# A change to a kernel

A Trainium2 kernel in Tile. Each change is traced through the code before it is run; then its result is given, and at the end why.

## The inputs

The reference program's inputs, by name, type and shape:

~~~text
x: float32 [8, 2048, 64]
adj: float32 [2048, 2048]
L0_gnn_H: float32 [2048, 64]
L0_gnn_W: float32 [64, 64]
L0_gnn_W_ind: float32 [64, 64]
L0_gnn_a_node: float32 [64]
L0_gnn_a_gn: float32 [64]
L0_gnn_a_ge: float32 [64]
L0_gnn_fcW: float32 [64, 128]
L0_gnn_fcb: float32 [128]
L0_gnn_av: float32 [128]
L1_gnn_W: float32 [64, 64]
L2_gnn_node_embeddings: float32 [2048, 16]
L2_gnn_weights_pool: float32 [16, 4, 64, 64]
L2_gnn_bias_pool: float32 [16, 64]
L3_gnn_intervention_value: float32 [1, 64]
L3_gnn_W1: float32 [64, 128]
L3_gnn_b1: float32 [64]
L3_gnn_W2: float32 [64, 64]
L3_gnn_b2: float32 [64]
~~~

## The kernel

This version passes the check below. Parts that the changes do not touch are left out, as marked.

~~~python
from contextlib import ExitStack
import concourse.bass as bass
import concourse.tile as tile
from concourse import mybir
from concourse.masks import make_identity, make_upper_triangular
from concourse._compat import with_exitstack
F32 = mybir.dt.float32
F32R = mybir.dt.float32r
BF16 = mybir.dt.bfloat16
I32 = mybir.dt.int32
U32 = mybir.dt.uint32
U8 = mybir.dt.uint8
AF = mybir.ActivationFunctionType
ALU = mybir.AluOpType
AX = mybir.AxisListType
PSUM = bass.MemoryType.PSUM
# ... lines 17 to 23 left out
SUM_LIMIT = 75.0
# ... lines 25 to 49 left out
):
    nc = tc.nc
    B, N, F = out.shape
    E = h_nt.shape[2]
    D = emb.shape[1]
    P = 128
    NT = N // P
    NP = B // 2
    C = 512
    NCH = N // C
    JT = C // P
    BF = B * F
    assert 2 * F == P and 2 * E == P and B == 8 and N % C == 0 and BF == C
    const = ctx.enter_context(tc.tile_pool(name="const", bufs=1))
    dram = ctx.enter_context(tc.tile_pool(name="dram", bufs=1, space=DRAM))
    adj_pool = ctx.enter_context(tc.tile_pool(name="adj", bufs=1, side="right"))
# ... lines 66 to 113 left out
    def split(pool, src, tag, bufs, shape, eng=nc.vector, pin=False):
        hi = pool.tile(shape, F32R, tag=f"{tag}h", name=f"{tag}h", bufs=bufs)
        lo = pool.tile(shape, F32R, tag=f"{tag}l", name=f"{tag}l", bufs=bufs)
        kept = tc.keep_in_program_order if pin else lambda i: i
        kept(nc.scalar.copy(hi, src))
        kept(eng.tensor_tensor(lo, src, hi.bitcast(F32) if eng is nc.gpsimd else hi, ALU.subtract))
        return hi, lo
    def mm(*args, **kw):
        tc.keep_in_program_order(nc.tensor.matmul(*args, **kw))
# ... lines 123 to 132 left out
    dinv = const.tile([P, NT], F32, name="dinv")
# ... lines 134 to 139 left out
    wrong = const.tile([P, 7], F32, name="wrong")
    nc.vector.memset(wrong, 0.0)
    va_scope = ExitStack()
    va = va_scope.enter_context(tc.tile_pool(name="va", bufs=1))
# ... lines 144 to 148 left out
    def staged(name):
        return va.tile([P, JT, P], F32, tag="x", name=name, bufs=2)
    def load_adj(t, g):
        tc.keep_in_program_order(nc.gpsimd.dma_start(adj[t][g], adj_t[t * P:(t + 1) * P, cols(g, N // 2)]))
    def adj_c(t, c):
        return adj[t][c // 2][:, cols(c % 2)]
# ... lines 155 to 165 left out
    x1_hbm = [dram.tile([P, NT, P], F32, name=f"x1_hbm{p}") for p in range(NP)]
# ... lines 167 to 182 left out
    LEND, LENT = 7, 8
    def column_halves(a):
        return [a[:, cols(g, N // 2)] for g in range(2)]
    def lent_tiles():
        tiles = []
        for i in range(2):
            more = adj_pool.tile([P, LENT // 2, N], F32R, tag=f"more{i}", name="adj_more")
# ... lines 190 to 204 left out
        slot = hy.tile([P, P], BF16, tag="slot", name="slot", bufs=2)
# ... lines 206 to 224 left out
    def later(n, f):
        pending.append([n, f])
    soon = []
    def after(n, f, *more):
        soon.append([n, lambda: (f(), after(*more) if more else None)])
    def tick():
        for e in pending + soon:
            e[0] -= 1
        while pending and pending[0][0] <= 0:
            pending.pop(0)[1]()
        for e in [e for e in soon if e[0] <= 0]:
            soon.remove(e)
            e[1]()
    places = {}
    xc, part = {}, {}
# ... lines 240 to 244 left out
        part[c] = split(va, xc.pop((p, c)), f"v{c}", 1, [P, JT, P], nc.gpsimd, p == 0)
    def products():
        deg1 = hy.tile([P, NT], F32, name="deg1")
        def degrees(g):
            du = pph.tile([P, 2, C], F32, tag="ph", name=f"du{g}", bufs=2)
# ... lines 250 to 282 left out
                row = va.tile([P, C], F32, tag="ut", name="inv", bufs=2)
# ... lines 284 to 287 left out
        for p in range(NP):
            for g in range(2):
                own = (2 * g, 2 * g + 1)
                ug = pph.tile([P, 2, C], F32, tag="ph", name="ug", bufs=2)
# ... lines 292 to 315 left out
                for c in own:
                    ut = va.tile([P, C], F32, tag="ut", name="ut", bufs=2)
# ... lines 318 to 322 left out
    def fill(n):
        for _ in range(n):
            if next(filler, None) == "wait":
                tick()
# ... lines 327 to 331 left out
    pph = ph_scope.enter_context(tc.tile_pool(name="ph", bufs=1, space=PSUM))
    with tc.tile_pool(name="pa_ps", bufs=1, space=PSUM) as pps:
# ... lines 334 to 336 left out
        xs = xs_scope.enter_context(tc.tile_pool(name="xs", bufs=1, side="right"))
# ... lines 338 to 422 left out
        pcm = pph.tile([P, 2, C], F32, tag="ph", name="pcm", bufs=2)
# ... lines 424 to 432 left out
        slot = pa.tile([P, NT, E], BF16, name="slot")
        nc.vector.tensor_tensor(slot, pcm, m_n, ALU.mult)
        def place():
# ... lines 436 to 440 left out
            wide = [P, NT, NT]
# ... lines 442 to 473 left out
        for t in range(NT):
            ph = pph.tile([P, 2, C], F32, tag="ph", name="ph", bufs=2)
# ... lines 476 to 542 left out
        filler = products()
# ... lines 544 to 604 left out
    mp0 = mix_scope.enter_context(tc.tile_pool(name="mix0", bufs=1, side="right"))
    with ExitStack() as pb_scope:
        pps = pb_scope.enter_context(tc.tile_pool(name="pb_ps", bufs=1, space=PSUM))
# ... lines 608 to 610 left out
        def begin(t):
            k = tiles.index(t)
            for ahead in tiles[k + 2:k + 4]:
                fetch_rows(ahead)
            hrow = hrows.pop(t)
            both = split(hrp, hrow[:, 0:BF], "hr", 2, [P, BF], nc.vector if t == 0 else nc.gpsimd, t == 0)
            ohs = one_hot.pop(t)
            S = len(ohs)
            ps = pps.tile([P, 12, 2, B], F32, tag="ps", name="ps", bufs=1)
            for s, o in enumerate(ohs):
                mm(ps[:, s].rearrange("p i b -> p (i b)"), lhsT=o, rhs=ts2, start=True, stop=True)
            R = pl.tile([P, 13, B], F32, tag="R", name="R", bufs=2)
            co = pl.tile([P, 12, B], F32, tag="co", name="co", bufs=2)
            def ratios():
                hold(nc.vector.tensor_tensor(
                    R[:, 0:S], ps[:, 0:S, 0, :], hrow[:, None, BF:BF + 8].to_broadcast([P, S, B]), ALU.add
                ))
                hold(nc.vector.tensor_reduce(
                    R[:, S], ps[:, 0:S, 1, :].rearrange("p s b -> p b s"), AX.X, ALU.add
                ))
                hold(nc.vector.reciprocal(R[:, 0:S + 1], R[:, 0:S + 1]))
                hold(nc.vector.tensor_tensor(
                    co[:, 0:S], ps[:, 0:S, 1, :], R[:, S:S + 1, :].to_broadcast([P, S, B]), ALU.mult
                ))
            return S, both, ohs, R, co, ratios
        tiles = [*range(NT - 2), NT - 1, NT - 2]
        now = begin(0)
        now[-1]()
        slots(tiles[1], pps, "mm", 3)
# ... lines 640 to 652 left out
        for k, t in enumerate(tiles):
            S, both, ohs, R, co, _ = now
            acc = pl.tile([P, B, F], F32, tag="acc", name="acc", bufs=2)
            for s in range(S):
                pz = pps.tile([P, C], F32, tag="mm", name="pz", bufs=3)
# ... lines 658 to 667 left out
                    slots(tiles[k + 2], pps, "mm", 3)
# ... lines 669 to 685 left out
    lp = lp_scope.enter_context(tc.tile_pool(name="l1", bufs=1))
    mp = mix_scope.enter_context(tc.tile_pool(name="mix", bufs=1, side="right"))
    lps_scope = ExitStack()
    lps = lps_scope.enter_context(tc.tile_pool(name="l1_ps", bufs=1, space=PSUM))
# ... lines 690 to 695 left out
    nc.vector.scalar_tensor_tensor(bp, w1_m[0:D].to_broadcast([D, F]), -1.0 / F, bp, op0=ALU.mult, op1=ALU.add)
    def wide(c):
        return slice(c * JT, (c + 1) * JT)
    uts, invs, gts, gns, inds, tts, rs = {}, {}, {}, {}, {}, {}, {}
    xn, done, stored, due = [], [0] * NP, set(), set()
    pin = tc.keep_in_program_order
    def normalized(pool, r, dst, centred, then):
# ... lines 703 to 710 left out
        def square():
            if not centred:
                pin(nc.vector.tensor_reduce(mean, r, AX.X, ALU.add))
# ... lines 714 to 717 left out
        def power():
            pin(nc.vector.tensor_reduce(var, squares, AX.X, ALU.add))
            pin(nc.vector.tensor_scalar(vare, var, 1.0 / F, EPS, op0=ALU.mult, op1=ALU.add))
            pin(nc.gpsimd.tensor_tensor(rstd, vare, neg_half[:, :groups], ALU.pow))
        def scale():
            pin(nc.vector.tensor_tensor(dst, src, rstd[:, :, None].to_broadcast(wide_r), ALU.mult))
            then()
        return square, 5, power, 9, scale
# ... lines 726 to 729 left out
            uts[i] = mp0.tile([P, C], F32, tag="ut0", name="ut0", bufs=2)
            nc.sync.dma_start(uts[i], u0_hbm[p][:, cols(c)])
            invs[i] = mp0.tile([P, C], F32, tag="inv0", name="inv0", bufs=2)
            nc.sync.dma_start(invs[i], inv_hbm[:, cols(c)])
    def mix_ind(i):
        pi = lps.tile([P, C], F32, tag="mm", name="pi", bufs=4)
        mm(pi, lhsT=bd_ind, rhs=uts.pop(i), start=True, stop=True)
        inds[i] = mp.tile([P, C], F32, tag="ind", name="ind", bufs=3)
        inv = invs.pop(i)
        after(3, lambda: pin(nc.vector.tensor_tensor(inds[i], pi, inv, ALU.mult)))
    def mix_g(i):
        p, c = divmod(i, NCH)
        gn = mp.tile([P, JT, P], F32, tag="gn", name="gn", bufs=2)
        nc.sync.dma_start(
            gn, gs_hbm.rearrange("(p t) f -> p t f", t=NT)[:, wide(c), p * P:(p + 1) * P]
        )
        gns[i] = gn
        pg = lps.tile([P, C], F32, tag="mm", name="pg", bufs=4)
# ... lines 748 to 750 left out
        pin(nc.scalar.activation(gts[i], pg, AF.Identity, bias=-1.0))
# ... lines 752 to 755 left out
    def mix_scores(i):
        t1 = []
        for src in (inds[i], gts[i]):
            for b in range(2):
                s = slice(b * F, (b + 1) * F)
                pf = lps.tile([P, C], F32, tag="mm", name="pf", bufs=4)
                mm(pf, lhsT=fc2[s, :], rhs=src[s, :], start=True, stop=True)
                t1.append(mp.tile([P, C], F32, tag="t1", name="t1", bufs=4))
                pin(nc.scalar.activation(t1[-1], pf, AF.Tanh, bias=fcb_col))
        tts[i] = t1[0:2]
        def differences():
            for b in range(2):
# ... lines 768 to 773 stand in the diff
        pd = lps.tile([P, C], F32, tag="mm", name="pd", bufs=4)
        for b in range(2):
            mm(pd[b * F:(b + 1) * F, :], lhsT=av2, rhs=tts[i][b], start=True, stop=True)
        th = mp.tile([P, C], F32, tag="th", name="th", bufs=1)
        pin(nc.scalar.activation(th, pd, AF.Tanh, scale=0.5))
        after(4, lambda: pin(
            nc.vector.scalar_tensor_tensor(inds[i], th, 1.0, inds[i], op0=ALU.add, op1=ALU.mult)
        ))
    def mix_end(i):
        p, c = divmod(i, NCH)
        r = rs.pop(i)
        pt = lps.tile([P, C], F32, tag="mm", name="pt", bufs=4)
        for j in range(JT):
            transpose(pt[:, cols(j, P)], inds[i][:, cols(j, P)])
        def end():
            nc.sync.dma_start(x1_hbm[p][:, wide(c), :], r)
            mix_x(i + 2)
            stored.add((p, c))
            if p == 0:
                first_parts(c, mixed)
            elif (p, c) in due:
                l1_parts(p, c)
        def add_up():
            pin(nc.vector.scalar_tensor_tensor(
                r, pt.rearrange("p (t f) -> p t f", f=P), 0.5, r, op0=ALU.mult, op1=ALU.add
            ))
        after(3, add_up, 0, *normalized(mp, r, r, False, end))
    def l1_parts(p, c):
# ... lines 802 to 826 stand in the diff
            done[p] += 1
            load_xn()
        dst = xn[p][:, wide(c), :] if p == NP - 1 else r
        after(4, add_up, 6, *normalized(lp, r, dst, True, end))
    room = []
    def load_xn():
        for p in range(NP - 1):
            if room and done[p] == NCH:
# ... lines 835 to 863 stand in the diff
            yield from layer1(p)
    remaining = filler
    filler = all_pairs()
    mix_load(0)
    mix_load(1)
    fill(24)
    mix_ind(0)
    fill(28)
    mix_g(0)
    mix_x(0)
# ... lines 874 to 893 stand in the diff
    mix_scope.close()
    xnp = ctx.enter_context(tc.tile_pool(name="xnp", bufs=1, side="right"))
    xn += [xnp.tile([P, NT, P], F32, tag=f"xn{p}", name=f"xn{p}") for p in range(NP)]
    def flat_x(name):
        return staged(name).rearrange("p t f -> p (t f)")
    ap_scope = ExitStack()
    ap_ = ap_scope.enter_context(tc.tile_pool(name="apt", bufs=1))
    el = ap_.tile([P, N], F32R, name="el")
    er = {}
    def make_er(c, et):
        er[c] = ap_.tile([P, C], F32R, tag="er", name="er", bufs=2)
        nc.scalar.copy(er[c], et)
# ... lines 906 to 909 left out
    ets = [load_emb(c, xn[NP - 1][:, wide(c), :].rearrange("p t f -> p (t f)")) for c in range(NCH)]
    def make_el(c):
        et = ets[c]
        nc.scalar.copy(el[:, cols(c)], et)
        for r in (slice(32, 64), slice(96, 128)):
            nc.vector.tensor_tensor(el[r, cols(c)], et[r, :], el[r, cols(c)], ALU.subtract)
        if c == 0:
            make_er(0, et)
        pb = lps.tile([P, JT, F], F32, tag="mm", name="pb", bufs=4)
        for j in range(JT):
            mm(pb[:, j, :], lhsT=et[0:D, cols(j, P)], rhs=bp, start=True, stop=True)
# ... lines 921 to 940 stand in the diff
    def x_parts(p, c):
        x_part[c] = split(va, xn[p][:, wide(c), :], f"v{c}", 1, [P, JT, P], nc.gpsimd, pin=True)
    accs, raws = {}, {}
    def apt_tile(c, t):
        s = lps.tile([P, C], F32, tag="mm", name="s", bufs=4)
        mm(s, lhsT=el[:, cols(t, P)], rhs=er[c], start=True, stop=True)
        pt = va.tile([P, C], F32, tag=("v0h", "v0l", "v1h", "v1l")[t % 4], name="pt", bufs=1)
        nc.scalar.activation(pt, s, AF.Exp)
        nc.vector.tensor_scalar(pt, pt, 1.0, None, op0=ALU.max)
        if t == 0:
            accs[c] = lp.tile([P, C], F32, tag="r", name="acc", bufs=2) if c else va.tile([P, C], F32, tag="v2h", name="acc", bufs=1)
# ... lines 952 to 955 left out
    def apt_end(c):
        sums = lps.tile([P, C], F32, tag="mm", name="sums", bufs=4)
        mm(sums, lhsT=ones, rhs=accs.pop(c), start=True, stop=True)
        rinv = lp.tile([P, C], F32, tag="ln_c", name="rinv", bufs=1)
        nc.vector.reciprocal(rinv, sums)
        for p in range(NP):
            raw = raws.pop((c, p))
# ... lines 963 to 966 left out
    for i, (c, t) in enumerate(order_ct):
        ahead += [apt_tile(*ct) for ct in order_ct[i + 2:i + 3]]
        pt = ahead.pop(0)
        if t == 0:
            ug = [pph.tile([P, 2, C], F32, tag="ph", name="ua", bufs=2) for _ in range(2)]
        for p in range(NP):
            mm(ug[p // 2][:, p % 2, :], lhsT=xn[p][:, t, :], rhs=pt, start=t == 0, stop=t == NT - 1)
            tick()
            tick()
            if t == NT - 1 and p % 2:
                for q in (p - 1, p):
                    raws[c, q] = flat_x("raw") if q < 2 else va.tile([P, C], F32, tag="ut", name="raw", bufs=2)
                    if q % 2:
                        nc.vector.tensor_copy(raws[c, q], ug[p // 2][:, q % 2, :])
                    else:
                        nc.scalar.copy(raws[c, q], ug[p // 2][:, q % 2, :])
# ... lines 983 to 991 left out
    later(8, lambda: apt_end(NCH - 1))
    for k in (0, 1):
        x_parts(0, k)
    def out_t(hbm, c, src, eng):
        ut = va.tile([P, C], F32, tag="ut", name="ut", bufs=2)
        if eng is nc.scalar:
            pin(nc.scalar.copy(ut, src))
        else:
            pin(nc.vector.tensor_copy(ut, src))
        nc.sync.dma_start(hbm[:, cols(c)], ut)
        return ut
    def natural(c, ut):
        pn = lps.tile([P, JT, P], F32, tag="mm", name="pn", bufs=4)
        for j in range(JT):
            transpose(pn[:, j, :], ut[:, cols(j, P)])
        x_part[c] = split(va, pn, f"v{c}", 1, [P, JT, P], pin=True)
    def turned_x(p, c):
        pt = lps.tile([P, C], F32, tag="mm", name="pt", bufs=4)
# ... lines 1010 to 1013 left out
        nc.sync.dma_start(bias[:, :, 0, :], bias_hbm[:, wide(c), :])
        x4 = xn[p][:, wide(c), :].rearrange("p t (b f) -> p t b f", f=F)
        pin(nc.gpsimd.tensor_tensor(x4, x4, bias.to_broadcast([P, JT, 2, F]), ALU.add))
        nc.sync.dma_start(xb_hbm[p, :, wide(c), :], xn[p][:, wide(c), :])
    aside = []
    def supports():
        for p in range(NP):
            for k, hbm in ((1, u1_hbm), (2, u2_hbm)):
                chunks = [2, 3, 0, 1] if p == 0 and k == 1 else [*range(NCH)]
# ... lines 1023 to 1028 stand in the diff
                            for i in range(2):
                                for c in own:
                                    mm(
                                        ug[:, c % 2, :], lhsT=x_part[q][i][:, t % JT, :], rhs=adj_c(t, c),
                                        start=t == chunks[0] * JT and i == 0,
                                        stop=t == chunks[-1] * JT + JT - 1 and i == 1,
# ... lines 1035 to 1040 stand in the diff
                            turned_x(p, q)
                        if k == 1 and g == 1 and q in uts:
                            natural(q, uts.pop(q))
                        if k == 2 and g == 1 and p + 1 < NP:
                            x_parts(p + 1, q)
                    for c in own:
                        ut = out_t(hbm[p], c, ug[:, c % 2, :], nc.scalar)
                        if k == 1 and g == 0:
                            uts[c] = ut
                        elif k == 1:
                            later(6 + 8 * (c % 2), lambda c=c, ut=ut: natural(c, ut))
# ... lines 1052 to 1058 stand in the diff
    lp_scope.close()
    l2_scope = ExitStack()
    l2 = l2_scope.enter_context(tc.tile_pool(name="l2", bufs=1))
    bd_v = on_diagonal(l2.tile([P, P], F32, name="bd_v"), w31_t[0:F, :])
    bd_e = on_diagonal(l2.tile([P, P], F32, name="bd_e"), w31_t[F:2 * F, :])
# ... lines 1064 to 1071 left out
    Q = 256
    UNITS = 2 * N // Q
    O4 = F // 4
    marks = l2.tile([P, 12], F32, name="marks")
    own4, odd16, odd32, flip = marks[:, 0:4], marks[:, 4:6], marks[:, 6:8], marks[:, 8:9]
    pin(nc.vector.tensor_reduce(own4, ident.rearrange("p (k m) -> p m k", m=4), AX.X, ALU.add))
    pin(nc.vector.tensor_reduce(odd16, ident.rearrange("p (k h i) -> p h k i", h=2, i=16), AX.XY, ALU.add))
    pin(nc.vector.tensor_reduce(odd32, ident.rearrange("p (k h i) -> p h k i", h=2, i=32), AX.XY, ALU.add))
# ... lines 1080 to 1084 left out
        pin(nc.vector.scalar_tensor_tensor(dst, src, mark, rounded.bitcast(F32), op0=ALU.mult, op1=ALU.subtract))
    e_parts = {}
    def load_e(c):
        e_parts[c] = staged("e").rearrange("p t f -> p (t f)")
        pin(nc.sync.dma_start(e_parts[c], emb_8[:, cols(c)]))
    def make_est(c):
        e = e_parts.pop(c)
        hi = va.tile([P, C], F32R, tag="ut", name="e_hi", bufs=2)
        pin(nc.scalar.copy(hi, e))
        signed_parts(e, e, hi, odd16)
        pin(nc.vector.tensor_scalar(hi, e, flip, None, op0=ALU.mult))
# ... lines 1096 to 1100 left out
    wst = [[], []]
    def load_raw(k, place):
        raw[k] = xnp.tile(wide_w, F32, tag=f"xn{place}", name="raw")
        pin(nc.sync.dma_start(raw[k], w_8[k]))
    def centred_raw(k):
        def add_up(i):
# ... lines 1107 to 1109 left out
            pin(nc.vector.tensor_reduce(
                sums_w[k][:, 0, r], raw[k][:, :, r].rearrange("p o i -> p i o"), AX.X, ALU.add
# ... lines 1112 to 1128 left out
    def split_raw(k):
        def rounded(i):
            if i == 0:
                w_hi[k] = xnp.tile(wide_w, F32R, tag="xn2", name="w_hi")
                if k == 0:
                    wst[0] += [
                        l2.tile([P, 4, P], F32R, tag=f"{'gw'[q // 4]}{q % 4}", name=f"wst{q}") for q in range(8)
                    ]
            pin(nc.scalar.copy(w_hi[k][:, parts_w[i], :], raw[k][:, parts_w[i], :]))
        def first_half(i):
            for q in (2 * i, 2 * i + 1):
                dst, rows = wst[0][q][:, :, (k % 2) * F:(k % 2 + 1) * F], slice(4 * q, 4 * q + 4)
                signed_parts(dst, raw[k][:, rows, :], w_hi[k][:, rows, :], odd32)
        def second_half(i):
            rows = parts_w[i]
            signed_parts(w_hi[k][:, rows, :], raw[k][:, rows, :], w_hi[k][:, rows, :], odd32)
            pin(nc.sync.dma_start(wst_hbm[:, rows, (k % 2) * F:(k % 2 + 1) * F], w_hi[k].bitcast(F32)[:, rows, :]))
        half = second_half if k // 2 else first_half
# ... lines 1147 to 1153 stand in the diff
        return [lambda: None] * n
    def keep_adj(t, g):
        pin(nc.sync.dma_start(adj_hbm[t - LEND, :, cols(g, N // 2)], adj[t][g].bitcast(F32)))
    for t in range(LEND, LEND + LENT):
        for g in range(2):
            aside += [((0, 2), f) for f in [lambda t=t, g=g: keep_adj(t, g), *idle(1)]]
    aside += [((1, 1), f) for f in [
# ... lines 1161 to 1165 left out
    aside += [((2, 1), f) for f in [
        lambda: load_raw(2, 0), lambda: load_raw(0, 1), *idle(12),
        *centred_raw(2), *centred_raw(0), *[lambda r=r: combine(r) for r in parts_w],
    ]]
    aside += [((2, 2), f) for f in [
# ... lines 1171 to 1176 stand in the diff
        t = xnp.tile([P, B, Q], F32, tag=f"xn{(3, 0, 1)[u % 3]}", name="xg")
        for half, hbm in zip(halves, terms[2 * k:2 * k + 2]):
            tc.keep_in_program_order(
                nc.sync.dma_start(t[half], hbm.rearrange("(b f) n -> f b n", f=F)[:, :, cols(c, Q)])
            )
        xg[u] = t.rearrange("p b (m n) -> p n (b m)", m=4)
    def load_est(c):
        est[c] = l2.tile([P, Q], F32R, tag=("e", "bias")[c % 2], name="est")
        tc.keep_in_program_order(nc.sync.dma_start(est[c].bitcast(F32), est_hbm[:, cols(c, Q)]))
    def bank(name):
        if wps is not None:
            return wps.tile([P, 2, Q], F32, tag="one", name=name, bufs=2).rearrange("p o n -> p (o n)")
        return lps.tile([P, C], F32, tag="mm", name=name, bufs=4)
    def first_h(p, c, h, kept=lambda i: i):
# ... lines 1191 to 1193 left out
        kept(nc.scalar.copy(h, pt))
# ... lines 1195 to 1197 left out
    def factor(c, h, w, bias, pinned=False):
# ... lines 1199 to 1202 left out
        if bias is not None:
            src = va.tile([P, JT, P], F32, tag="ut", name="src", bufs=2)
            nc.vector.tensor_tensor(src, pr, bias.to_broadcast([P, JT, P]), ALU.add)
        x_part[c] = split(va, src, f"v{c}", 1, [P, JT, P], pin=pinned)
    h = [None] * NCH
# ... lines 1208 to 1224 stand in the diff
        if s % 2 == 0:
            pw = wps.tile([P, 2, 2, Q], F32, tag="two", name="pw", bufs=1)
            banks = [pw[:, j] for j in range(2)]
        else:
            banks = [wps.tile([P, 2, Q], F32, tag="one", name="pw", bufs=2) for _ in range(2)]
        for i in range(2):
            q, o = divmod(2 * (O4 // 2 * hf + s) + i, 4)
            for j, r in enumerate(halves):
                mm(banks[j][:, i, :], lhsT=wst[k][q][r, o, :], rhs=est[c][r, :], start=True, stop=True)
        dst = w_half[k][:, :, 4 * s:4 * s + 4]
        if s % 2 == 0:
            pin(nc.scalar.copy(dst, pw.rearrange("p j o n -> p n (j o)")))
        else:
            for j, (bank, eng) in enumerate(zip(banks, (nc.vector, nc.vector if k and s > 3 else nc.scalar))):
                copy = eng.tensor_copy if eng is nc.vector else eng.copy
                pin(copy(dst[:, :, 2 * j:2 * j + 2], bank.rearrange("p o n -> p n o")))
    def pick(dst, src, m, first):
        if first:
# ... lines 1243 to 1248 stand in the diff
        if v % 2 == 0 and k == 0:
            py[v] = pph.tile([P, 2, 4, 4, H], F32, tag="ph", name="py", bufs=2)
        both = py[v - v % 2]
        for i in range(4):
            for j in range(4):
                n = O4 * j + 4 * v + i
                mm(
                    both[32 * j:32 * (j + 1), v % 2, i], lhsT=xg[2 * c + k][:, n], rhs=w_four[k][:, n],
                    start=k == 0 and i == 0, stop=k == 1 and i == 3,
                )
        if v % 2 and k:
            dst = sums_2[:, c % 2, 4 * v - 4:4 * v + 4, hf * H:(hf + 1) * H]
            src = both.rearrange("p a i m o -> p (a i) m o")
            for m in range(4):
                picks.append(lambda m=m: pick(dst, src[:, :, m, :], m, m == 0))
    def chunk_end(c):
        ys, xs, stds = [], [], []
        end = c == UNITS // 2 - 1
        def store():
            for j in range(4):
                pin(nc.sync.dma_start(
                    y_hbm[c, O4 * j:O4 * (j + 1)].rearrange("g b m o -> (b m) g o"),
                    sums_2[32 * j:32 * (j + 1), c % 2],
                ))
            for h in range(2):
                xs.append(va.tile([P, NP, P], F32, tag="ut", name="xb", bufs=2))
                pin(nc.sync.dma_start(xs[h], xb_hbm[:, :, 2 * c + h, :].rearrange("q p f -> p q f")))
        def load():
            for h in range(2):
                ys.append(staged("y"))
# ... lines 1279 to 1282 left out
        def add():
            for h in range(2):
                pin((nc.vector if end else nc.gpsimd).tensor_tensor(ys[h], ys[h], xs[h], ALU.add))
        def square(h):
            pin(nc.scalar.activation(xs[h], ys[h], AF.Square))
        def power(h):
            var, rstd = (l2.tile([P, B], F32, tag=f"ln_{n}", name=f"ln_{n}", bufs=2) for n in "vr")
            pin(nc.vector.tensor_reduce(var, grouped(xs[h]), AX.X, ALU.add))
            pin(nc.vector.tensor_scalar(var, var, 1.0 / F, EPS, op0=ALU.mult, op1=ALU.add))
            pin(nc.gpsimd.tensor_tensor(rstd, var, neg_half[:, :B], ALU.pow))
            stds.append(rstd)
        def scale():
            for h in range(2):
                r, y = stds[h][:, :, None].to_broadcast([P, B, F]), grouped(ys[h])
                if end:
                    pin(nc.vector.tensor_tensor(
                        xn[0][:, 2 * c + h, :].rearrange("p (b f) -> p b f", f=F), y[:, 0:2], r[:, 0:2], ALU.mult
                    ))
                pin((nc.vector if end else nc.gpsimd).tensor_tensor(y, y, r, ALU.mult))
            for h in range(2):
                pin(nc.sync.dma_start(x3_hbm[:, :, 2 * c + h, :].rearrange("q p f -> p q f"), ys[h]))
        pieces = [lambda f=f, h=h: f(h) for f in (square, power) for h in range(2)]
        return store, load, add, *pieces, scale
# ... lines 1306 to 1311 left out
    def at(slot, period, f):
        hooks.setdefault((slot, period), []).append(f)
    for c in range(1, UNITS // 2):
        at(4 * c - 2, 0, lambda c=c: load_est(c))
    ends = [chunk_end(c) for c in range(UNITS // 2)]
    for c, stages in enumerate(ends[:-1]):
        for (slot, period), f in zip(((5, 2), (5, 3), (7, 0), (7, 2), (7, 3), (8, 0), (8, 1), (8, 2)), stages):
# ... lines 1319 to 1322 left out
    SLOTS = 2 * UNITS
    def first_tiles():
        xn[0] = xnp.tile([P, NT, P], F32, tag="xn0", name="x30")
        load_first(0, NT - 4)
    at(SLOTS - 3, 0, first_tiles)
    at(SLOTS, 0, lambda: [first_turn(q) for q in range(3)])
# ... lines 1329 to 1339 stand in the diff
                f()
            del picks[:2]
            if g > 0:
                multiply(g - 1, period)
            if g == SLOTS:
# ... lines 1345 to 1349 left out
    def return_adj(tiles, eng):
        for t in tiles:
            for g in range(2):
                pin(eng.dma_start(adj[t][g].bitcast(F32), adj_hbm[t - LEND, :, cols(g, N // 2)]))
    return_adj(range(LEND, LEND + LENT // 2), nc.gpsimd)
# ... lines 1355 to 1361 stand in the diff
    STEPS = 3
    rows = l2.tile([P, 2, P], F32, tag="e", name="rows")
    more = l2.tile([P, 2, P], F32, tag="bias", name="more")
    be, b2 = rows[:, 0:1, :], rows[:, 1:2, :]
    bd_e2, bd_o = more[:, 0, :], more[:, 1, :]
    def last_constants():
# ... lines 1368 to 1371 left out
        pin(nc.vector.tensor_reduce(mean2[:, 1:3], b2g, AX.X, ALU.add))
# ... lines 1373 to 1375 left out
    def fold():
        pm = lps.tile([P, 3, P], F32, tag="mm", name="pm", bufs=4)
        for i, (l, r) in enumerate(((bd_v2, bd_v), (bd_v2, bd_e), (b2c.to_broadcast([P, P]), bd_e))):
            mm(pm[:, i, :], lhsT=l, rhs=r, start=True, stop=True)
        for i, dst in enumerate((bd_v2, bd_e2, be[:, 0, :])):
            nc.vector.tensor_copy(dst, pm[:, i, :])
        pm1 = lps.tile([P, 1], F32, tag="mm", name="pm1", bufs=4)
        mm(pm1, lhsT=bd_v, rhs=b2c, start=True, stop=True)
        nc.vector.tensor_tensor(b1s, pm1, b1, ALU.add)
    later(120, fold)
    def with_bias(p, c):
        xs = xn[p][:, wide(c), :]
        nc.gpsimd.tensor_tensor(xs, xs, b2.to_broadcast([P, JT, P]), ALU.add)
    def finish(p, c, h):
        po = lps.tile([P, JT, P], F32, tag="mm", name="po", bufs=4)
        for j in range(JT):
            mm(po[:, j, :], lhsT=h[:, cols(j, P)], rhs=bd_o, start=True, stop=True)
        r = staged("r")
        nc.vector.tensor_tensor(r, po, xn[p][:, wide(c), :], ALU.add)
        layernorm(va, grouped(r), grouped(r), centred=True, small=l2, tag="ut", bufs=2)
# ... lines 1396 to 1400 left out
    left = l2.tile([P, NT, NCH], F32, tag="m", name="left")
# ... lines 1402 to 1407 left out
    def check():
        t, k = checks.pop(0)
        ar = va.tile([P, C], F32R, tag="ut", name="ar", bufs=2)
        nc.scalar.copy(ar, seen_a)
        nc.vector.scalar_tensor_tensor(
            ar.bitcast(F32), seen_a, 1.0, ar.bitcast(F32), op0=ALU.mult, op1=ALU.not_equal,
            accum_out=left[:, t, k:k + 1],
# ... lines 1415 to 1426 left out
        else:
            nc.vector.tensor_reduce(wrong[:, 4:5], left.rearrange("p t k -> p (t k)"), AX.X, ALU.add)
            nc.vector.tensor_reduce(wrong[:, 6:7], left_d, AX.X, ALU.add)
            nc.vector.tensor_reduce(total, wrong, AX.X, ALU.add)
            def add_up():
                pl = lps.tile([1, 1], F32, tag="mm", name="pl", bufs=4)
# ... lines 1433 to 1440 left out
    def opening():
        uo = [pph.tile([P, 2, C], F32, tag="ph", name="u", bufs=2) for _ in range(2)]
# ... lines 1443 to 1460 left out
        for n, _ in enumerate(work):
# ... lines 1462 to 1464 left out
            if n == 28:
                while waiting:
                    waiting.pop(0)()
# ... lines 1468 to 1471 left out
        for n, _ in enumerate(passes([*range(LEND, 12)])):
# ... lines 1473 to 1478 left out
        for n, _ in enumerate(passes([*range(12, NT)])):
# ... lines 1480 to 1491 left out
    waiting = list(waiting)
    for p in range(NP):
# ... lines 1494 to 1496 left out
        for step in range(STEPS):
# ... lines 1498 to 1501 left out
            for g in range(2):
                own = (2 * g, 2 * g + 1)
                if p == 0 and step == 0:
                    u = {c: opened[c] for c in own}
                else:
                    ug = pph.tile([P, 2, C], F32, tag="ph", name="u", bufs=2)
# ... lines 1508 to 1572 left out
):
    nc = tc.nc
    B, N, F = x.shape
    E = h_en.shape[0]
    D = emb.shape[1]
    P = 128
    NT = N // P
    NP = B // 2
    C = 512
    NCH = N // C
    JT = C // P
    assert 2 * F == P and 2 * E == P and fc_w.shape[1] == P and B % 2 == 0 and N % C == 0
    const = ctx.enter_context(tc.tile_pool(name="const", bufs=1))
    dram = ctx.enter_context(tc.tile_pool(name="dram", bufs=1, space=DRAM))
# ... lines 1587 to 1653 left out
    with ExitStack() as l0:
# ... lines 1655 to 1668 left out
        with ExitStack() as hy:
            keep = hy.enter_context(tc.tile_pool(name="keep", bufs=1))
            h_t, gn_b, c_t, half_ge, neg_ha, one_a = ([] for _ in range(6))
            with tc.tile_pool(name="pre", bufs=1) as pre, tc.tile_pool(
                name="pre_ps", bufs=2, space=PSUM
            ) as pps:
# ... lines 1675 to 1688 left out
                for p in range(NP):
# ... lines 1690 to 1699 left out
                    for c in range(NCH):
# ... lines 1701 to 1703 left out
                        ph = pps.tile([P, C], F32, tag="mm", name="ph", bufs=4)
                        nc.tensor.matmul(ph, lhsT=bd_w, rhs=x_t[:, cols(c)], start=True, stop=True)
                        evacuate(ht[:, cols(c)], ph)
                        pn = pps.tile([P, C], F32, tag="mm", name="pn", bufs=4)
# ... lines 1708 to 1713 left out
                        pg = pps.tile([P, C], F32, tag="mm", name="pg", bufs=4)
                        nc.tensor.matmul(pg, lhsT=bd_gn, rhs=ht[:, cols(c)], start=True, stop=True)
                        evacuate(gb[:, cols(c)], pg)
                        psc = pps.tile([P, C], F32, tag="mm", name="psc", bufs=4)
# ... lines 1718 to 1783 left out
                    wide = [P, NT * 2, E]
# ... lines 1785 to 1797 left out
            with tc.tile_pool(name="edge", bufs=1) as ep, tc.tile_pool(
# ... lines 1799 to 1840 left out
        adj_pool = ctx.enter_context(tc.tile_pool(name="adj", bufs=1, side="right"))
# ... lines 1842 to 1847 left out
        def product(psum, lhs, plus_identity=False):
            u = [psum.tile([P, C], F32, tag=f"u{c}", name=f"u{c}", bufs=1) for c in range(NCH)]
            for t in range(NT):
                for c in range(NCH):
                    own = plus_identity and t // JT == c
# ... lines 1853 to 1862 left out
        dinv = const.tile([P, NT], F32, name="dinv")
        with tc.tile_pool(name="deg_b", bufs=1) as dbp:
            inv_deg = dbp.tile([P, N], F32, name="inv_deg")
            with tc.tile_pool(name="deg", bufs=1) as dp, tc.tile_pool(
                name="deg_ps", bufs=2, space=PSUM
            ) as dps:
                part = dp.tile([P, N], F32, name="part")
# ... lines 1870 to 1886 left out
            with tc.tile_pool(name="mix", bufs=1) as mp, tc.tile_pool(
                name="mix_ps", bufs=1, space=PSUM
            ) as mps:
                for p in range(NP):
                    u = product(mps, lambda t, p=p: xn[:, p, t, :])
                    for c in range(NCH):
                        gt = mp.tile([P, C], F32, tag="gt", name="gt", bufs=2)
                        nc.sync.dma_start(gt, g_hbm[p][:, cols(c)])
                        ut = mp.tile([P, C], F32, tag="ut", name="ut", bufs=2)
                        nc.scalar.copy(ut, u[c])
                        pi = mps.tile([P, C], F32, tag="mm", name="pi", bufs=4)
# ... lines 1898 to 1903 left out
                                pf = mps.tile([P, C], F32, tag="mm", name="pf", bufs=4)
# ... lines 1905 to 1908 left out
                        pd = mps.tile([P, C], F32, tag="mm", name="pd", bufs=4)
# ... lines 1910 to 1921 left out
    with tc.tile_pool(name="l1", bufs=1) as lp, tc.tile_pool(name="l1_ps", bufs=1, space=PSUM) as lps:
        bd_w1 = on_diagonal(lp, w1_t, "bd_w1")
        for p in range(NP):
# ... lines 1925 to 1929 left out
            for c in range(NCH):
                ut = lp.tile([P, C], F32, tag="ut", name="ut", bufs=3)
                evacuate(ut, u[c])
                po = lps.tile([P, JT, P], F32, tag="mm", name="po", bufs=4)
# ... lines 1934 to 1943 left out
    with tc.tile_pool(name="l2c", bufs=1) as cp:
# ... lines 1945 to 1947 left out
        with tc.tile_pool(name="apt", bufs=1) as ap_:
# ... lines 1949 to 1953 left out
            with tc.tile_pool(name="max_ps", bufs=1, space=PSUM) as xps:
                rmax = ap_.tile([P, NT], F32, name="rmax")
                for t in range(NT):
                    part = ap_.tile([P, 2], F32, tag="part", name="part", bufs=2)
# ... lines 1958 to 1981 left out
            with tc.tile_pool(name="apt_ps", bufs=1, space=PSUM) as aps:
# ... lines 1983 to 2009 left out
        with tc.tile_pool(name="l2", bufs=1) as lp, tc.tile_pool(name="l2_ps", bufs=1, space=PSUM) as lps:
# ... lines 2011 to 2017 left out
            for p in range(NP):
                u1n = lp.tile([P, NT, P], F32, tag="u1n", name=f"u1n{p}")
                u = product(lps, lambda t, p=p: xn[:, p, t, :])
                for c in range(NCH):
                    ut = lp.tile([P, C], F32, tag="ut", name="ut", bufs=1)
# ... lines 2023 to 2062 left out
    with tc.tile_pool(name="l3", bufs=1) as lp, tc.tile_pool(name="l3_ps", bufs=1, space=PSUM) as lps:
# ... lines 2064 to 2072 left out
        for p0 in range(0, NP, 2):
# ... lines 2074 to 2079 left out
            for step in range(STEPS):
                last = step == STEPS - 1
                for p in (p0, p0 + 1):
# ... lines 2083 to 2086 left out
                    for c in range(NCH):
                        ts = slice(c * JT, (c + 1) * JT)
                        ut = lp.tile([P, C], F32, tag="ut", name="ut", bufs=2)
# ... lines 2090 to 2093 left out
                        ph = lps.tile([P, C], F32, tag="mm", name="ph", bufs=4)
# ... lines 2095 to 2098 left out
                        po = lps.tile([P, JT, P], F32, tag="mm", name="po", bufs=4)
# ... lines 2100 to 2134 left out
def kernel(**inputs):
# ... lines 2136 to 2141 left out
    B, N, F = a["x"].shape
# ... lines 2143 to 2210 left out
~~~

## The check

Each version is built for the chip and then run in the instruction-level simulator with its race detector on. The run must end, and the outputs must be finite and agree with the reference within bounds. A version can fail by a data race, a semaphore race, a deadlock, NaN or inf, wrong values, a read of memory that it has not written, or a refusal by the build. The simulator fills memory that was never written with NaN and refuses most reads of bytes that still belong to an earlier tile. Tile gives a tile its slot at its first write; tiles of one tag take their slots in the order in which the code first writes them, while other ready work may be reordered; a deadlock over slots is found when the kernel is built.

## Change 1, to the kernel above

~~~diff
--- before.py
+++ after.py
@@ -768,6 +768,7 @@
                 pin(nc.vector.tensor_tensor(t1[b], t1[b], t1[2 + b], ALU.subtract))
         pin(nc.gpsimd.tensor_tensor(inds[i], inds[i], gts[i], ALU.subtract))
         after(5, differences)
+    def mix_sum(i):
         r, gn = rs[i], gns.pop(i)
         after(8, lambda: pin(nc.gpsimd.tensor_tensor(r, r, gn, ALU.add)))
     def mix_weigh(i):
@@ -802,25 +803,44 @@
         if (p, c) not in stored:
             due.add((p, c))
             return
-        y = staged("y")
-        nc.sync.dma_start(y, x1_hbm[p][:, wide(c), :])
-        def scale():
-            pin(nc.gpsimd.tensor_tensor(y, y, dinv[:, wide(c), None].to_broadcast([P, JT, P]), ALU.mult))
-        def cast():
-            part[p, c] = split(va, y, f"v{c}", 1, [P, JT, P], pin=True)
-        after(16, scale, 6, cast)
+        def begin(k):
+            y = staged("y")
+            nc.sync.dma_start(y, x1_hbm[p][:, wide(c), :])
+            def scale():
+                pin(nc.gpsimd.tensor_tensor(y, y, dinv[:, wide(c), None].to_broadcast([P, JT, P]), ALU.mult))
+            def cast():
+                part[p, c] = split(va, y, f"v{c}", 1, [P, JT, P], pin=True)
+                left(k)
+            after(16, scale, 6, cast)
+        ask(begin)
+    asked, taken, free_again = [], [0], set()
+    def ask(f):
+        asked.append(f)
+        serve()
+    def serve():
+        while asked and (taken[0] < 2 or taken[0] - 2 in free_again):
+            taken[0] += 1
+            asked.pop(0)(taken[0] - 1)
+    def left(k):
+        free_again.add(k)
+        serve()
+    x1s = {}
     def l1_load(p, c):
-        x1 = staged("x1")
-        nc.sync.dma_start(x1, x1_hbm[p][:, wide(c), :])
-        return x1
-    def l1_end(p, c, ut, x1):
+        def begin(k):
+            x1 = staged("x1")
+            nc.sync.dma_start(x1, x1_hbm[p][:, wide(c), :])
+            x1s[p, c] = k, x1
+        ask(begin)
+    def l1_end(p, c, ut):
         po = lps.tile([P, JT, P], F32, tag="mm", name="po", bufs=4)
         for j in range(JT):
             mm(po[:, j, :], lhsT=ut[:, cols(j, P)], rhs=bd_w1, start=True, stop=True)
         r = lp.tile([P, JT, P], F32, tag="r", name="r", bufs=2)
         def add_up():
             pin(nc.vector.tensor_tensor(r, po, dinv[:, wide(c), None].to_broadcast([P, JT, P]), ALU.mult))
+            k, x1 = x1s.pop((p, c))
             pin(nc.gpsimd.tensor_tensor(r, r, x1, ALU.add))
+            left(k)
         def end():
             if p < NP - 1:
                 nc.sync.dma_start(x2_hbm[p][:, wide(c), :], r)
@@ -835,29 +855,32 @@
                 done[p] = 0
                 nc.scalar.dma_start(xn[p], x2_hbm[p][:])
     def layer1(p):
-        for g in range(2):
+        u, held = {}, [None, None]
+        for g, quarters in ((0, (0, 1, 2)), (1, (0, 1, 2)), (0, (3,)), (1, (3,))):
             own = (2 * g, 2 * g + 1)
-            ug = None
-            for t in range(NT):
-                while (p, t // JT) not in part:
+            for q in quarters:
+                while (p, q) not in part:
                     yield "wait"
-                if ug is None:
-                    ug = pph.tile([P, 2, C], F32, tag="ph", name="u1", bufs=2)
-                    u = {c: ug[:, c % 2, :] for c in own}
-                for i in range(2):
-                    for c in own:
-                        mm(
-                            u[c], lhsT=part[p, t // JT][i][:, t % JT, :], rhs=adj_c(t, c),
-                            start=t == 0 and i == 0, stop=t == NT - 1 and i == 1,
-                        )
-                        tick()
-                        yield
-                if g == 1 and p + 1 < NP and t % JT == JT - 1:
-                    l1_parts(p + 1, t // JT)
-            for k, c in enumerate(own):
-                ut = va.tile([P, C], F32, tag="ut", name="ut", bufs=2)
-                pin(nc.scalar.copy(ut, u[c]))
-                later(6 + 8 * k, lambda p=p, c=c, ut=ut, x1=l1_load(p, c): l1_end(p, c, ut, x1))
+                if held[g] is None:
+                    held[g] = pph.tile([P, 2, C], F32, tag="ph", name="u1", bufs=2)
+                    u.update({c: held[g][:, c % 2, :] for c in own})
+                for t in range(q * JT, (q + 1) * JT):
+                    for i in range(2):
+                        for c in own:
+                            mm(
+                                u[c], lhsT=part[p, q][i][:, t % JT, :], rhs=adj_c(t, c),
+                                start=t == 0 and i == 0, stop=t == NT - 1 and i == 1,
+                            )
+                            tick()
+                            yield
+                if g == 1 and p + 1 < NP:
+                    l1_parts(p + 1, q)
+            if quarters == (3,):
+                for k, c in enumerate(own):
+                    ut = va.tile([P, C], F32, tag="ut", name="ut", bufs=2)
+                    pin(nc.scalar.copy(ut, u[c]))
+                    l1_load(p, c)
+                    later(5 + 6 * k, lambda p=p, c=c, ut=ut: l1_end(p, c, ut))
     def all_pairs():
         yield from remaining
         for p in range(NP):
@@ -874,20 +897,21 @@
     mix_x(1)
     fill(4)
     for i in range(steps + 1):
-        k = 9 if i > NCH else 8
+        k = 12 if i > NCH else 11
+        if i > 0:
+            mix_weigh(i - 1)
         if i < steps:
             mix_scores(i)
-            fill(k)
-        if i > 0:
-            mix_end(i - 1)
             fill(k)
         if i + 1 < steps:
             mix_load(i + 2)
             mix_ind(i + 1)
             mix_g(i + 1)
-            fill(k)
         if i < steps:
-            mix_weigh(i)
+            mix_sum(i)
+        fill(k)
+        if i > 0:
+            mix_end(i - 1)
             fill(k)
     while len(stored) < steps:
         fill(1)
@@ -921,20 +945,24 @@
         bias = va.tile([P, JT, F], F32, tag="ut", name="bias", bufs=2)
         nc.scalar.copy(bias, pb)
         nc.sync.dma_start(bias_hbm[:, wide(c), :], bias)
-    fill(32)
+    room.append(True)
+    load_xn()
+    fill(40)
     for c in range(NCH):
         make_el(c)
-        fill(16)
-        if c == 1:
-            room.append(True)
-            load_xn()
-    norms = staged("emb").rearrange("p t f -> p (t f)")[:, 0:NT * D].rearrange("p (t d) -> p t d", d=D)
-    nc.sync.dma_start(norms, emb.rearrange("(t p) d -> p t d", p=P))
-    nc.vector.tensor_tensor(norms, norms, norms, ALU.mult)
+        fill(12)
     nrm = ap_.tile([P, NT], F32, name="nrm")
-    nc.vector.tensor_reduce(nrm, norms, AX.X, ALU.add)
-    nc.vector.tensor_reduce(wrong[:, 5:6], nrm, AX.X, ALU.max)
-    nc.vector.tensor_scalar(wrong[:, 5:6], wrong[:, 5:6], SUM_LIMIT, None, op0=ALU.is_gt)
+    def bound(k):
+        norms = staged("emb").rearrange("p t f -> p (t f)")[:, 0:NT * D].rearrange("p (t d) -> p t d", d=D)
+        nc.sync.dma_start(norms, emb.rearrange("(t p) d -> p t d", p=P))
+        def largest():
+            pin(nc.vector.tensor_tensor(norms, norms, norms, ALU.mult))
+            pin(nc.vector.tensor_reduce(nrm, norms, AX.X, ALU.add))
+            pin(nc.vector.tensor_reduce(wrong[:, 5:6], nrm, AX.X, ALU.max))
+            pin(nc.vector.tensor_scalar(wrong[:, 5:6], wrong[:, 5:6], SUM_LIMIT, None, op0=ALU.is_gt))
+            left(k)
+        after(14, largest)
+    ask(bound)
     for _ in filler:
         pass
     x_part = {}
@@ -1023,6 +1051,9 @@
                 uts = {}
                 for g in range(2):
                     own = (2 * g, 2 * g + 1)
+                    closing = (p, k, g) == (NP - 1, 2, 1)
+                    if closing:
+                        chunks = [1, 2, 0, 3]
                     ug = pph.tile([P, 2, C], F32, tag="ph", name="u", bufs=2)
                     for q in chunks:
                         for t in range(q * JT, (q + 1) * JT):
@@ -1035,6 +1066,10 @@
                                     )
                                     tick()
                                     yield
+                            if closing and q == 2 and t % JT == JT - 2:
+                                begin_slots()
+                            if closing and (q in (0, 3) or t == 2 * JT + JT - 1) and opening_forms:
+                                form(0, opening_forms.pop(0))
                             if aside and aside[0][0] <= (p, k):
                                 aside.pop(0)[1]()
                         if k == 1 and g == 0:
@@ -1052,7 +1087,6 @@
                     if (p, k, g) == (NP - 1, 2, 0):
                         for u in range(2):
                             load_unit(u)
-                        load_est(0)
     filler = supports()
     fill(12)
     ap_scope.close()
@@ -1147,7 +1181,7 @@
         return [lambda i=i: rounded(i) for i in range(4)] + [lambda i=i: half(i) for i in range(4)]
     def second_stack():
         for q in range(8):
-            w = va.tile([P, 4, P], F32R, tag=f"v{q % 4}{'hl'[q // 4]}", name="wst", bufs=1)
+            w = va.tile([P, 4, P], F32R, tag=f"v{(1, 1, 2, 2, 0, 0, 3, 3)[q]}{'hl'[q % 2]}", name="wst", bufs=1)
             nc.sync.dma_start(w.bitcast(F32), wst_hbm[:, 4 * q:4 * q + 4, :])
             wst[1].append(w)
     def idle(n):
@@ -1171,6 +1205,8 @@
         *split_raw(0), lambda: load_raw(1, 1), *split_raw(2), lambda: load_raw(3, 0),
         *centred_raw(1), *split_raw(1), *centred_raw(3), *split_raw(3),
     ]]
+    aside += [((3, 1), lambda: load_est(0))]
+    wps = None
     xg, est = {}, {}
     def load_unit(u):
         c, k = divmod(u, 2)
@@ -1208,17 +1244,18 @@
     def first(c, n):
         h[c] = first_h(0, c, l2.tile([P, C], F32, tag=f"g{c}", name=f"h{c}"))
         later(n, lambda: factor(c, h[c], bd_e, None))
-    for _ in filler:
-        pass
-    assert not aside
-    second_stack()
     H = F // 2
-    lps_scope.close()
-    wps_scope = ExitStack()
-    wps = wps_scope.enter_context(tc.tile_pool(name="w_ps", bufs=1, space=PSUM))
-    w_half = [adj_pool.tile([P, Q, H], F32, tag=f"more{i}", name="w_half") for i in range(2)]
-    w_four = [w.rearrange("p (m n) o -> p n m o", m=4) for w in w_half]
-    sums_2 = xnp.tile([P, 2, O4, F], F32, tag="xn2", name="sums_2")
+    w_half, w_four, scopes = [], [], {}
+    opening_forms = [*range(8)]
+    def lend(i):
+        w_half.append(adj_pool.tile([P, Q, H], F32, tag=f"more{i}", name="w_half"))
+        w_four.append(w_half[i].rearrange("p (m n) o -> p n m o", m=4))
+    def begin_slots():
+        nonlocal wps
+        lps_scope.close()
+        scopes["w"] = ExitStack()
+        wps = scopes["w"].enter_context(tc.tile_pool(name="w_ps", bufs=1, space=PSUM))
+        lend(0)
     picks = []
     def form(g, s):
         (c, hf), k = divmod(g // 2, 2), g % 2
@@ -1243,6 +1280,12 @@
             pin(nc.vector.tensor_scalar(dst, src, own4[:, m:m + 1], None, op0=ALU.mult))
         else:
             pin(nc.vector.scalar_tensor_tensor(dst, src, own4[:, m:m + 1], dst, op0=ALU.mult, op1=ALU.add))
+    for _ in filler:
+        pass
+    assert not aside and not opening_forms
+    second_stack()
+    lend(1)
+    sums_2 = xnp.tile([P, 2, O4, F], F32, tag="xn2", name="sums_2")
     py = {}
     def multiply(g, v):
         (c, hf), k = divmod(g // 2, 2), g % 2
@@ -1329,11 +1372,11 @@
     at(SLOTS, 2, lambda: load_first(NT - 4, NT - 2))
     for q in range(2):
         at(SLOTS, 1 + q, lambda q=q: factor(q, h[q], bd_e, None, True))
-    for g in range(SLOTS + 1):
+    for g in range(1, SLOTS + 1):
         for period in range(4):
             for f in hooks.pop((g, period), ()):
                 f()
-            if g < SLOTS:
+            if 0 < g < SLOTS:
                 form(g, 2 * period)
                 form(g, 2 * period + 1)
             for f in picks[:2]:
@@ -1355,7 +1398,7 @@
     store()
     load()
     return_adj(range(LEND + LENT // 2, LEND + LENT), nc.sync)
-    wps_scope.close()
+    scopes["w"].close()
     wps = None
     lps_scope = ExitStack()
     lps = lps_scope.enter_context(tc.tile_pool(name="l3_ps", bufs=1, space=PSUM))
~~~

### Trace

1. The hunks, in order.
- `mix_sum` split off: the GpSimd add `r += gn` gets its own call.
- `l1_parts`, `l1_load`, `l1_end`: tiles of tag `x` (pool `va`, 2 slots) now pass through the queue `ask`/`serve`/`left`; new dict `x1s`.
- `layer1`: order g0 q0-2, g1 q0-2, g0 q3, g1 q3; two `ph` tiles held; delays 5 and 11.
- Mix loop: reordered, three fills of 11 or 12; tags `ind`, `t1`, `gn`, `mm`.
- `room`/`load_xn` earlier; `norms` goes through `ask(bound)`.
- `supports`: in the last group, chunks `[1, 2, 0, 3]`, `begin_slots()` and eight `form(0, s)`.
- `load_est(0)` moves to `aside` at (3, 1); `wps = None` early.
- `second_stack`: new tag order.
- `lend`, `begin_slots`: close `lps`, open `w_ps`, take `more0`.
- Slot loop starts at g = 1; `scopes["w"].close()`.

2. Names. `serve`, `asked` and `x1s` are bound before the mix loop runs. Does `left` clash with `left = l2.tile([P, NT, NCH], F32, tag="m", name="left")`? That rebinding is in the last layer; every `left(k)` call belongs to layer 1 or `bound`, fired by ticks far earlier. `nonlocal wps` finds `wps = None` in the kernel function. `form`, `est`, `wst` and `opening_forms` are bound before `for _ in filler`, which alone reaches p = 3.

3. Mix loop. `chunks = [2, 3, 0, 1]` gives NCH = 4, so N = 2048, NT = 16, JT = 4, NP = 4. Trip i: weigh(i-1), scores(i), fill 11, ind/g(i+1), sum(i), fill 11, end(i-1), fill 11.
- `tts[i]`: `differences` fires 5 ticks after scores(i); weigh(i) comes 33 steps later.
- `inds[i+1]`: written 3 ticks after `mix_ind`, read by scores 22 steps later. At that write `inds[i-1]`, `inds[i]`, `inds[i+1]` are live: 3, and `bufs=3`.
- The weigh product (after 4) precedes `mix_end(i-1)` by 22 steps.
- `t1`, 4 slots: weigh(i-1) is traced before scores(i) writes the next four, so the readers come first.
- `mm`, 4 slots: `pd`, four `pf`, `pi`, `pg`, `pt`. The fourth `pf` needs `pd`'s slot; `th` reads it at once. `pi` is read after 3 ticks, and the fourth later tile comes 22 steps on.
- `rs[i]` in `mix_sum(i)`: `mix_x(i + 2)` runs in `end`, 3+0+5+9 = 17 ticks after `mix_end`. `mix_end(i-2)` to `mix_sum(i)` spans two fills, 22 steps. 22 exceeds 17 if each step ticks; the ticks of `products()` lie in lines left out.

4. Tag `x` queue. Ticket k is served only when k-2 is in `free_again`, and `left(k)` follows the last reader's trace (`split`, the GpSimd add, `largest`). So a ticketed tile never waits for a reader traced later. Is `x1s.pop((p, c))` filled in time? After g0 q3 of pair p, the asks are x1(0), x1(1). `add_up` fires at 5+4 = 9 and 11+4 = 15 ticks. The latest y, asked at the end of g1 q2, holds its ticket 16+6 = 22 ticks; g0 q3 takes 4·2·2 = 16. So it leaves 6 ticks after the x1 asks. x1(0) takes the other ticket at once, x1(1) at tick 6, before 15. At tick 16 (end of g1 q3) both have left. Asks: y(p+1, 3), x1(2), x1(3). y and x1(2) are served; x1(3) follows when x1(2) leaves at 9, before 15. When a y is delayed into `due`, its ask comes from `end()` at another time, and a KeyError becomes possible. Mix trips take about 36 steps, four per pair 144, against 128 matmuls per pair, so layer 1 trails the mix and waits with ticks; a stored chunk gives one y per trip, 22 of 36 ticks held. Two y tickets at once are then rare. `make_el` and `load_emb` take no printed `staged` tile.

5. `part` staleness and tags `v{q}`. `l1_parts(p + 1, q)` is called after g1 has read quarter q; g0 read q0-2 earlier and q3 just before. The new `split` into `v{q}` (1 slot) therefore comes after all readers of `part[p, q]`. Keys carry p, so nothing stale is found.

6. PSUM in `layer1`. `start=t == 0 and i == 0` falls in q0, `stop` in q3, per `u[c]`. Each `u[c]` is 512 fp32, a whole bank, so four open groups sit in four banks. The Trainium skill, "PSUM — Partial Sum Buffer", warns that a second first matmul in the same bank and quadrant clears the other group's bits; no bank is shared here. `ph` has 2 slots: pair p+1's g0 tile takes the slot whose two copies were traced after g0 q3. `ut` (2 slots): the copies at tick 16 follow the `l1_end` matmuls at 5 and 11. The `bias` tiles of `make_el` share `ut` and are read by a DMA at once.

7. Closing group flags. With `chunks = [1, 2, 0, 3]`, start is `t == 4 and i == 0`, the first matmul traced; stop is t = 15. Correct. `x_part[2]` and `[3]` come from `later(6 ...)`/`later(14 ...)` in k = 1, long done.

8. `begin_slots()` fires at q = 2, `t % 4 == 2`, t = 10. Any `lps` tile after the close? `turned_x` and `natural` need k == 1; `x_parts` needs p+1 < NP; `bank` switches to `wps`. Banks: `ph` 2×2 = 4; `two` is 2·2·256·4 = 4096 bytes, 2 banks; `one` 2×2048 bytes, 2 banks. Total 8. `lps` opened after `pph`, so the close keeps stack order.

9. Form count. `t == 2 * JT + JT - 1` is 11: one; q = 0 and q = 3: four each. Nine chances for eight forms, so `not opening_forms` holds, and the first follows `lend(0)`. `form(0, s)` has k = 0, c = 0: it reads `wst[0]`, written by `split_raw(0)` and `split_raw(1)` at (2, 2), and `est[0]`, loaded at (3, 1). The (2, 2) list has about 34 items plus its centring steps, one per t; (2,2), (3,1) and (3,2) g0 offer 80 pops. Rows `halves` into separate banks, as `banks[j]` gives.

10. Does `lend(0)` take `more0` while the group still reads it? `LEND, LENT = 7, 8`, `LENT // 2` = 4: `more0` holds t = 7..10, `more1` t = 11..14, by shape; the mapping lines are left out. The closing order reads t = 4..7, then 8, 9, 10, and only then lends. t = 11 and 12..14 lie in `more1`, lent after the filler ends. The `keep_adj` reads at (0, 2) are earlier. First write of `w_half[0]` follows all readers, so no slot cycle.

11. `second_stack`, `lend(1)`, `sums_2` come after the filler, before `form(1, ·)` and `multiply(0, ·)`. Tags v1, v2, v0, v3 with h/l give eight distinct tags. Hooks at g = 0: `at(4 * c - 2, ...)` starts at 2, stages at 5; none printed is skipped.

12. Weighing. No certain fault was found. Possible ones, by order: a build error from `rs[i]` or `x1s.pop`, then a slot cycle on tag `x` from an unprinted un-ticketed user. The riskiest new access is the write into `more0` inside the closing group, closed by `t % JT == JT - 2` at t = 10. The version is expected to pass.

Verdict before the run: it passes the check (chance of passing: 62 in 100).

### Result

The version deadlocked.

~~~text
DeadlockException: Deadlock detected!
Tile inv0_3789 (needed by I-3790, InstDMACopy from kernel.py::733) is waiting for a slot of tag 'inv0' (without tag= or offset=, a tile's tag is its name) of pool 'mix0' (bufs=2); all of that tag's slots are held by inv0_3484, inv0_3666.
Tile gn_3794 (needed by I-3795, InstDMACopy from kernel.py::743) is waiting for a slot of tag 'gn' (without tag= or offset=, a tile's tag is its name) of pool 'mix' (bufs=2); all of that tag's slots are held by gn_3489, gn_3671.
Tile r_3626 (needed by I-3643, InstTensorTensor from kernel.py::840) is waiting for a slot of tag 'r' (without tag= or offset=, a tile's tag is its name) of pool 'l1' (bufs=2); all of that tag's slots are held by r_3535, r_3564.
Tile y_3645 (needed by I-3646, InstDMACopy from kernel.py::808) is waiting for a slot of tag 'x' of pool 'va' (bufs=2); all of that tag's slots are held by x1_3605, x1_3609.
Tile r_3779 (needed by I-3780, InstDMACopy from kernel.py::221) is waiting for a slot of tag 'r' (without tag= or offset=, a tile's tag is its name) of pool 'mix' (bufs=2); all of that tag's slots are held by r_3468, r_3638.
Tile ut0_3893 (needed by I-3894, InstDMACopy from kernel.py::731) is waiting for a slot of tag 'ut0' (without tag= or offset=, a tile's tag is its name) of pool 'mix0' (bufs=2); all of that tag's slots are held by ut0_3664, ut0_3787.
Tile pd_3746 (needed by I-3747, InstMatmult from kernel.py::122) is waiting for a slot of tag 'mm' of pool 'l1_ps' (bufs=4); all of that tag's slots are held by pi_3668, po_3621, po_3652, pt_3705.
If the tiles on a line above must be live at the same time, raise bufs= for their tag or give some of them another tag.
  line 2250, in kernel: with tile.TileContext(nc) as tc:
~~~

## Trying a fix

The line that closes the circle is `r_3626`, a tile of `l1_end`: I-3643, the product of `add_up` at line 840, waits for tag `r` of pool `l1`, two slots, held by `r_3535` and `r_3564`. Change 1 puts g0 q3 and g1 q3 16 ticks apart. With g0 closed at tick 0, its `l1_end` calls come at 5 and 11, and their last uses 4+6+5+9 = 24 ticks later, at 29 and 35. The first `l1_end` of g1 comes at 21 and its pinned `add_up` at 25, ahead of the pinned `scale` that must free its slot. `y_3645` waits on `x1_3605` behind that `add_up`; the `mm` line lists its `po_3621`. The `mix` and `mix0` lines likely follow from the stopped engines. Each `r` must end before the second next one starts. Cutting the 6-tick gap before `square` does so without another 2 KiB slot and without moving a ticket.

~~~diff
--- before.py
+++ after.py
@@ -848,5 +848,5 @@
             load_xn()
         dst = xn[p][:, wide(c), :] if p == NP - 1 else r
-        after(4, add_up, 6, *normalized(lp, r, dst, True, end))
+        after(4, add_up, 1, *normalized(lp, r, dst, True, end))
     room = []
     def load_xn():
~~~

The last uses of the g0 tiles move to ticks 24 and 30, before the third and fourth `add_up` at 25 and 31. The margin is one tick, exact because each matmul ticks once. The squares keep their six-tick spacing. Tickets of tag `x` keep their times, so `x1s.pop` should still find its key. Pair 3 writes `xn` five ticks earlier, still after each `make_el`. The closing group's lending and early forms, never simulated so far, remain the main risk. Chance of passing: 66 in 100.

The patched version passed the check.

The run confirms that shortening the gap before `square` is enough: no deadlock remains, and the early forms, the lending and the `x1s.pop` calls pass too, though the patched version was not run on a chip. The patch cures the fault for the check and keeps the whole change. It gives up five ticks of slack before pinned work and leaves a one-tick margin. `bufs=3` on tag `r` would be another place, untested, given 2 KiB more per partition.

## Why change 1 failed

The case turns on Tile's slot rule, applied while the instructions are ordered: a first write waits until the slot's earlier tile has had its last use, and `pin` keeps the traced order of the instructions it wraps. In the passing kernel the two halves of a pair closed 64 ticks apart, so each half's chains had ended before the next half's first `add_up`. The build stops, so no simulator run is reached.

On a chip. The build stops while the instructions are being ordered, so no program exists and nothing reaches a chip.

The trace in hindsight. No step counted tag `r` of pool `l1`, though its `bufs=2` and `after(4, add_up, 6, *normalized(lp, r, dst, True, end))` are printed. Step 4 computed when `add_up` fires but used it only for `x1s.pop`; step 6 checked the slots of `ph` and `ut` only.

Step 4 had the asks y(p+1, 3), x1(2), x1(3) in the right order but released x1(3) by the wrong ticket. By `taken[0] - 2 in free_again`, x1(3) waits for y, which leaves at 22, not for x1(2) at 9; its `add_up` at 15 would then have met a KeyError. In the message `x1_3605` and `x1_3609` come close together and `y_3645` after them, so there y had likely gone into `due` and both x1 asks were served at once.

Step 3 counted `mm` for mix tiles only and omitted `po`. Its 17 ticks for `mix_end` should be 18, because an entry added with delay 0 inside `tick` fires one tick later; 22 still exceeds it. The weigh product comes 4 ticks after its call, so it precedes `mix_end` by about 18 steps, not 22, which is still enough. Step 12 feared a slot cycle on `x`, which was the wrong tag; the `x` wait is downstream. The other feared faults, `rs[i]` and `x1s.pop`, did not fire: those lines stand in the patched version, which passed.

To carry over. When a change brings deferred epilogues closer together, sum each callback chain to its last reader for every tag it allocates, and compare the live count with `bufs`. A pinned first write traced before the work that frees its slot deadlocks when that work is pinned behind it on the same engine, as here, or cannot run before it for another reason.
